# A change to a kernel

A Trainium2 kernel in raw Bass. Each change is traced through the code before it is run; then its result is given, and at the end why.

## The inputs

From the reference program:

~~~python
kernel_name = 'mk_adj_preln_d4_adj_512_2d96b9'
~~~

The reference program's inputs, by name, type and shape:

~~~text
x: float32 [3327, 512]
adj: int32 [3327, 3327]
L0_gnn_W_self: float32 [512, 512]
L0_gnn_b_self: float32 [512]
L0_gnn_W_nb: float32 [512, 512]
L0_gnn_b_nb: float32 [512]
L0_gnn_W_comb: float32 [1024, 512]
L0_gnn_b_comb: float32 [512]
L1_gnn_W: float32 [8, 512, 64]
L1_gnn_a: float32 [8, 128]
L2_gnn_W: float32 [4, 128, 128]
L2_gnn_a: float32 [4, 256]
L3_gnn_W: float32 [512, 512]
L3_gnn_a1: float32 [512]
L3_gnn_a2: float32 [512]
~~~

## The kernel

This version passes the check below. Parts that the changes do not touch are left out, as marked.

~~~python
import concourse.bass as bass
from concourse import mybir
from contextlib import ExitStack
N, D, P = 3327, 512, 128
NT = 26
LAST = N - (NT - 1) * P
NEG = -9000000000000000.0
HEADS = [1, 8, 4, 1]
FP32 = mybir.dt.float32
I32 = mybir.dt.int32
BF16 = mybir.dt.bfloat16
FP16 = mybir.dt.float16
U32 = mybir.dt.uint32
ALU = mybir.AluOpType
ACT = mybir.ActivationFunctionType
AX = mybir.AxisListType
NK = 16
LROW = 20
NSEG = 5
SEG = 666
PART = SEG + 8
HALF = 256
ROW = 2 * HALF + 8
WIDE = 2 * HALF + 16
LOW = -1e30
GUESS = float(0x5F3759DF - (1 << 30) - (1 << 22))
TILES_WITH = [26, 25, 21, 16, 11, 7, 4, 2, 1, 1, 1, 1, 1, 1, 1]
SLOTS = [sum(t < n for n in TILES_WITH) for t in range(NT)]
TOTAL = sum(SLOTS)
ORDER = [23, 24, 21, 22, 19, 20, 17, 18, 16, 25, 14, 15, 12, 13, 11, 9, 10, 7, 8, 5, 6, 4, 0, 1, 2, 3]
FIRST = [sum(SLOTS[t] for t in ORDER[:s]) for s in range(NT + 1)]
NS = 32
FIRST_XV = 14
NX = 5
PAIRS = {1: 0, 2: 0, 3: 0, 4: 1, 5: 2, 6: 2, 7: 3, 8: 3, 15: 6}
def units(l, t):
    pairs = PAIRS[SLOTS[t]] if l == 1 else 0
    return [(2 * k, 2) for k in range(pairs)] + [(k, 1) for k in range(2 * pairs, SLOTS[t])]
def aided(l, t):
    return {15: 4, 8: 2, 7: 2, 6: 1, 5: 1, 4: 1}.get(SLOTS[t], 0) if l == 2 else 0
def aided_ahead(l, s):
    return sum(aided(i, t) for i in range(1, l + 1) for t in (ORDER if i < l else ORDER[:s]))
def units_ahead(l, s):
    return sum(len(units(i, t)) for i in range(1, l + 1) for t in (ORDER if i < l else ORDER[:s]))
def halvings(n):
    steps = []
    while n > 1:
        steps.append((n, min(n // 2, 2)))
        n -= steps[-1][1]
    return steps
class Signals(dict):
    def __init__(self, nc, ctx, prefix):
        super().__init__()
        self.nc, self.ctx, self.prefix = nc, ctx, prefix
    def __missing__(self, name):
        self[name] = self.ctx.enter_context(self.nc.semaphore(self.prefix + name))
        return self[name]
class Steps:
    def __init__(self, e, sem):
        self.e, self.sem, self.n = e, sem, 0
    def __call__(self, instruction):
        instruction.then_inc(self.sem, 1)
        self.n += 1
    def wait(self):
        if self.n:
            self.e.wait_ge(self.sem, self.n)
def rows(t):
    return min(P, N - t * P)
def pieces(t):
    return [(0, P)] if t < NT - 1 else [(0, 112), (112, LAST)]
def places():
    base, before, held, at = {}, {}, [None] * NS, 0
    for l in range(4):
        for s, t in enumerate(ORDER):
            if at + SLOTS[t] > NS:
                at = 0
            base[l, s] = at
            for k in range(SLOTS[t]):
                before[l, s, k] = held[at]
                held[at] = (l, s, k)
                at += 1
    return base, before
def dense(nc, ctx, g, dr):
    f, WE, st, ident = g["f"], g["WE"], g["small"], g["ident"]
    S = Signals(nc, ctx, "n_")
    ps, ps2 = g["psum"][:, 0, :], g["psum"][:, 1, :]
    brow, ones = g["brow"], g["ones"]
    hT = f(0, 4 * N).rearrange("p (k n) -> p k n", n=N)
    WH = f(13312, NT * D).rearrange("p (t o) -> p t o", o=D)
    base = 13312 * 2
    DB, U = f(base, N), f(base + 3328, N)
    ADJ = f(base + 6656, N).bitcast(I32)
    V = f(base + 9984, N)
    PT = f(base + 13312, NT * P).rearrange("p (t i) -> p t i", i=P)
    WDB = f(base + 13312, 4 * P).rearrange("p (k i) -> p k i", i=P)
    assert base + 13312 + NT * P <= g["arena_words"]
    XT, YT, VT, H, HT, BI = (f(base + D * k, D) for k in range(6))
    W = f(base + 3328, 4 * D).rearrange("p (k o) -> p k o", k=4)
    W2 = f(base + 3328 + 4 * D, 4 * D).rearrange("p (k o) -> p k o", k=4)
    columns = [(j, min(D, N - j)) for j in range(0, N, D)]
    groups = [(c, [(j, min(P, N - j * P)) for j in range(c, min(c + 4, NT))]) for c in range(0, NT, 4)]
    def got(e, name):
        e.wait_ge(S[name], 1)
        e.sem_clear(S[name])
    def step(e, name, instruction):
        instruction.then_inc(S[name], 1)
        e.wait_ge(S[name], 1)
        e.sem_clear(S[name])
    def sync(e):
        def at(i):
            return bass.ds(nc.s_assert_within(i * P - ((i + 7) >> 5), 0, N - P, skip_runtime_bounds_check_because="i < 26"), P)
        def move(dst, src, **how):
            e.dma_start(dst, src, **how).then_inc(S["moved"], 16)
            e.wait_ge(S["moved"], 16)
            e.sem_clear(S["moved"])
        def add_rows(l, i):
            move(XT, (dr["x"] if l <= 1 else dr["XS"][l - 2])[at(i), :])
            if l:
                move(YT, dr["Y"][at(i), :])
            if l == 1:
                move(VT, dr["V"][at(i), :])
            e.sem_inc(S["vector_turn"], 1)
            if l:
                got(e, "sync_turn")
                move((dr["out"] if l == 4 else dr["XS"][l - 1])[at(i), :], XT)
                if l < 4:
                    e.sem_inc(S["vector_turn"], 1)
        for l in range(4):
            NH, F = HEADS[l], D // HEADS[l]
# ... lines 130 to 166 left out
    def tensor(e):
        def product(w, n):
            for k in range(4):
                last = e.matmul(ps[:, 0:n], HT[:, k * P:(k + 1) * P], w(k), start=k == 0, stop=k == 3)
            return last
        for l in range(4):
            NH, F = HEADS[l], D // HEADS[l]
# ... lines 174 to 206 left out
    def vector(e):
        def v(instruction):
            step(e, "v_step", instruction)
# ... lines 210 to 225 left out
        for l in range(4):
            NH, F = HEADS[l], D // HEADS[l]
# ... lines 228 to 249 left out
            for h in range(NH):
                if l:
                    got(e, "vector_turn")
                    e.tensor_copy(WDB, WE[:, l - 1, :, h:h + 1].broadcast_to([P, 4, P])).then_inc(S["tensor_turn"], 1)
                    for q, (j, n) in enumerate(columns):
                        got(e, "vector_turn")
                        after = "tensor_turn" if q < len(columns) - 1 else "sync_turn"
                        e.tensor_copy(DB[:, j:j + n], ps[:, 0:n]).then_inc(S[after], 1)
                with e.Fori(0, NT):
# ... lines 259 to 274 left out
                    for c, js in groups:
                        got(e, "vector_turn")
                        full = [j for j, n in js if n == P]
                        last = e.tensor_copy(PT[:, c:c + len(full), :], ps[:, 0:len(full) * P].rearrange("p (t i) -> p t i", i=P))
                        for j, n in js[len(full):]:
                            last = e.tensor_copy(PT[0:n, j, :], ps[0:n, (j - c) * P:(j - c + 1) * P])
                        last.then_inc(S["tensor_turn"], 1)
# ... lines 282 to 285 left out
    def scalar(e):
        for l in range(4):
            with e.Fori(0, NT):
                if l == 3:
                    got(e, "scalar_turn")
                    e.activation(VT, VT, ACT.Exp).then_inc(S["vector_turn"], 1)
                got(e, "scalar_turn")
                e.activation(H, XT, ACT.Relu, bias=st[:, 9:10], scale=st[:, 8:9]).then_inc(S["tensor_turn"], 1)
            for h in range(HEADS[l] if l else 0):
                with e.Fori(0, NT):
                    got(e, "scalar_turn")
                    e.activation(U, U, ACT.Exp, bias=st[:, 11:12], accum_out=st[:, 10:11]).then_inc(S["vector_turn"], 1)
    return dict(sync=sync, tensor=tensor, vector=vector, scalar=scalar)
def edges(nc, ctx, g, dr):
    f, psum = g["f"], g["psum"]
    ident, WE = g["ident"], g["WE"]
    S = Signals(nc, ctx, "s_")
    g["flag_set"] = S["flag"]
    at = [0]
    def take(n, shape=None, dt=None):
        v = f(at[0], n)
        at[0] += n
        if dt is not None:
            v = v.bitcast(dt)
        return v if shape is None else v.rearrange(shape[0], **shape[1])
    by_tile = lambda n: ("p (t c) -> p t c", dict(t=NT))
    X = take(NT * D, ("p (t o) -> p t o", dict(o=D)))
    WLF = [take(4 * WIDE) for _ in range(2)]
    W0 = [w[:, 0:4 * D].rearrange("p (k o) -> p k o", k=4) for w in WLF]
    WL = [w.rearrange("p (k a o) -> p k a o", k=4, a=2) for w in WLF]
    R = take(NT * LROW, by_tile(LROW))
    lists_at = at[0]
    LR = take(NT * LROW, by_tile(LROW))
    IDX, IDP, NID = take(NT * NK, by_tile(NK), U32), take(NT * NK, by_tile(NK), U32), take(NT, None, U32)
    EMPTY = take(NT * NK, by_tile(NK))
    assert at[0] - lists_at >= NSEG * PART // 2
    MARK = [f(lists_at, NSEG * PART // 2).bitcast(FP16)]
    SM = take(2 * NT * 8, ("p (a t h) -> p a t h", dict(a=2, h=8)))
    COUNT, FOUND, DEG, RDEG, CAP = (take(NT) for _ in range(5))
    HS = take(4 * NT, ("p (k t) -> p k t", dict(k=4)))
    B3, ones16 = take(HALF, None, BF16), take(P // 2, None, BF16)
    UPPER = take(P)
    NCL = NK + 1
    CLASS = take(NCL)
    KIND, AHEAD, ONES = take(NCL * NT), take(NCL * NT + 1), take(NCL * NT)
    RANK, RANK8 = take(NT), take(NT * 8, ("p (t c) -> p t c", dict(c=8)))
    RANKI, TILEI, TILEF, ADDR = take(NT, None, I32), take(NT, None, I32), take(NT), take(NT, None, U32)
    PICK, COLUMN, CAND2, tmp16 = take(NSEG * 8, None, U32), take(NSEG * 8), take(NSEG * 8), take(NK)
    START, EIGHT = take(NSEG), take(4, None, FP16)
    ST6, MV = take(NT * 6, ("p (t c) -> p t c", dict(c=6))), take(NT * 2, ("p (t c) -> p t c", dict(c=2)))
    RS, NM, HV, TT = take(NT), take(NT), take(NT), take(NT)
    hsum, mrow, fl, LONE = take(4), take(ROW), take(5), take(NT - 1)
    small = [take(20) for _ in range(2)]
    HH = [take(D) for _ in range(2)]
    H, SQ = HH
    HT = [take(D, ("p (k i) -> p k i", dict(k=4))) for _ in range(2)]
    WO = [take(WIDE) for _ in range(2)]
    ring = at[0]
    GB = take(NS * WIDE, ("p (n o) -> p n o", dict(o=WIDE)))
    after = at[0]
# ... lines 346 to 349 left out
    ADJ = [take(NSEG * SEG)]
    TO = [WO[0][:, 0:D], WO[1][:, 0:D], take(D), take(D)]
    PARTS = [v[0:1, 0:HALF].bitcast(BF16) for v in (KIND, AHEAD, take(HALF))]
    assert at[0] <= after
    at[0] = after
    AB = [f(after + D * n, D) for n in range(6)]
    ADJ = [take(NSEG * SEG), take(NSEG * SEG), ADJ[0]]
    assert at[0] <= g["arena_words"], at[0]
    at[0] = after
    XV = [take(2 * D) for _ in range(NX)]
    E = [take(NK * 8) for _ in range(2)]
    most, rden = take(16), take(16)
    ROWS = WO + [v[:, 0:WIDE] for v in XV[0:2]]
    Y = [take(D) for _ in range(2)]
# ... lines 364 to 368 left out
    p_num = [psum[:, 2, :], psum[:, 3, :], psum[:, 0, :]]
    p_wh, p_sc = [psum[:, b:b + 2, 0:HALF + 8] for b in (6, 4)], psum[:, 5, 0:16]
    first = [(1.7, ("turn", 0))] + [(3.5, ("mix", 0, k)) for k in range(4)] + [(3.5, ("bias", 0))]
    second = [(1.7, ("turn", 1))] + [(3.5, ("mix", 1, k)) for k in range(4)] + [(4.4, ("bias", 1))]
    own_work = [(1.95, ("own", t, part)) for t in range(NT) for part in range(2)]
    work = first + own_work[:8] + second + own_work[8:]
    total, spent = sum(w for w, _ in work), 0.0
    JOBS = [[] for _ in range(NT + 1)]
# ... lines 377 to 380 left out
    BANKS = [("turn", 0), ("mix", 0), ("turn", 1), ("mix", 1), ("turn", 3)]
    GROUPS = [(0, 5), (5, 13), (13, NT)]
    NORMS = {2: 0, 4: 1, 10: 2}
    BASE, BEFORE = places()
    SETS, SET_OF, at_set = {}, {}, 0
    for l in (1, 2, 3):
        s = 0
        while s < NT:
            t, n = ORDER[s], SLOTS[ORDER[s]]
            c = 2 if ORDER[s + 1:s + 2] == [t + 1] and SLOTS[t + 1] == n and BASE[l, s + 1] == BASE[l, s] + n else 1
            for i in range(c):
                SET_OF[l, s + i] = (at_set, i, c)
            SETS[at_set] = (l, s, c)
            at_set, s = at_set + 1, s + c
    XV_AFTER = [next(r for r in range(max(s, FIRST_XV), NT) if r == NT - 1
                     or NT * (FIRST[r + 1] - FIRST[FIRST_XV]) >= (s - 2) * (TOTAL - FIRST[FIRST_XV])) for s in range(NT)]
    STEP_OF_LAST = ORDER.index(NT - 1)
    SETUP = dict(ident=2, xpad=3, mark=9, eight=10, start=11, id=13, upper=15, mrow=20, ones=21, we=22, ones16=23, classes=24, line=25,
                 sm=26, cap=26 + len(set(SLOTS)))
    def bank(kind, which, k):
        return 4 * BANKS.index((kind, which)) + k
    def wait_pieces(e, name, t, n):
        e.wait_ge(S[name + "_0"], 16 * n)
        if t == NT - 1:
            e.wait_ge(S[name + "_1"], 16)
    def start_pieces(e, name, t, dst, src):
        for q, (a, b) in enumerate(pieces(t)):
            e.dma_start(dst(a, b), src(a, b)).then_inc(S[f"{name}_{q}"], 16)
    def wait_gather(e, l, s):
        e.wait_ge(S[f"gather{s % 8}"], 16 * (l * sum(SLOTS[t] for t in ORDER[s % 8::8]) + sum(SLOTS[t] for t in ORDER[s % 8:s + 1:8])))
    def wait_used(e, l, s, k):
        n = FIRST[s] + k + 1
        if l == 0:
            e.wait_ge(S["added"], adds_ahead(s + 1))
        elif l < 3:
            e.wait_ge(S["summed"], units_ahead(l, s) + max(i for i, (first, _) in enumerate(units(l, ORDER[s])) if first <= k) + 1)
        else:
            e.wait_ge(S["blended"], n)
    def adds_ahead(s):
        return sum(max(len(halvings(SLOTS[t])), 1) for t in ORDER[:s])
    def wait_num_read(e, l, s):
        if l < 3:
            e.wait_ge(S["x_new"], l * NT + s + 1)
        else:
            e.wait_ge(S["y"], s + 1)
    def ht_of(m, t):
        return HT[m % 2] if m >= NT else X[:, t, :].rearrange("p (k i) -> p k i", k=4)
    def wait_out(e, name, t):
        n, last = (4, NT - 1) if name == "tout" else (2, STEP_OF_LAST)
        e.wait_ge(S[f"{name}{t % n}_0"], 16 * (t // n + 1))
        if t == last:
            e.wait_ge(S[f"{name}{t % n}_1"], 16)
    def wait_products(e, m):
        if m < NT:
            e.wait_ge(S["own_self"], m + 1)
        else:
            e.wait_ge(S["proj"], m - NT + 1)
    def row_buffer(l, s):
        return WO[s % 2] if l == 0 else ROWS[s % 4]
    def wait_stored(e, l, s):
        e.wait_ge(S[f"stored{s % 4}"], 16 * (l * len(range(s % 4, NT, 4)) + s // 4 + 1))
        if s == STEP_OF_LAST:
            e.wait_ge(S["stored_end"], 16 * (l + 1))
    def halves(v):
        return v.rearrange("p (a o) -> p a o", a=2)
    def sync(e):
        def load_adj(t):
            if t >= 3:
                e.wait_ge(S["mark"], t - 2)
            if t == NT - 1:
                e.wait_ge(S["adjpad"], 1)
            buf = ADJ[t % 3].bitcast(I32)
            start_pieces(e, f"adj{t % 3}", t, lambda a, b: buf[a:b, 0:N], lambda a, b: dr["adj"][t * P + a:t * P + b, :])
        def load_x(k):
            a, b = GROUPS[k]
            b = min(b, NT - 1)
            e.dma_start(X[:, a:b, :], dr["x"][a * P:b * P, :].rearrange("(t p) o -> p t o", p=P)).then_inc(S[f"x{k}"], 16)
            if k == 2:
                e.wait_ge(S["setup"], SETUP["xpad"])
                t = NT - 1
                start_pieces(e, "xc", t, lambda a, b: X[a:b, t, :], lambda a, b: dr["x"][t * P + a:t * P + b, :])
        def wl(i):
            e.wait_ge(S[("own_nb", "own_self")[i]], NT)
            e.wait_ge(S[f"pw{i}"], 16)
            e.wait_ge(S[f"pw{i + 2}"], 16)
            src = dr["PW"][i + 2].rearrange("p (k a o) -> p k a o", k=4, a=2)
            for a in range(2):
                e.dma_start(WL[i][:, :, a, 0:HALF], src[:, :, a, :]).then_inc(S[f"wl{i}"], 16)
        e.dma_start(g["brow"][0:1, 1, :], dr["b_comb"].rearrange("(a n) -> a n", a=1)).then_inc(S["bcomb"], 16)
        load_adj(0)
# ... lines 471 to 488 left out
        for n in range(6):
            l, s = divmod(n, 2)
            l, NH = l + 1, HEADS[l + 1]
            F = D // NH
            if l < 3:
# ... lines 494 to 520 left out
        for l in range(4):
# ... lines 522 to 534 left out
            elif l == 2:
                e.wait_ge(S["hsum"], 3)
                e.dma_start(dr["T"][3][N, 0:D].rearrange("(k p) -> p k", p=P), hsum, allow_slow_non_contiguous=True).then_inc(S["mean_out"], 16)
                e.dma_start(dr["T"][3][N:N + 1, D:ROW], mrow[0:1, HALF:HALF + 8]).then_inc(S["mean_out"], 16)
        for k in range(5):
            e.wait_ge(S[f"pw{k}"], 16)
        e.wait_ge(S["pb_out"], 16)
        e.wait_ge(S["out"], 16 * NT)
    def tensor(e):
        def prep_bank(n, fn):
            if n >= 2:
                e.wait_ge(S["bank_out"], n - 1)
            for c in range(3):
                fn(p_prep[n % 2], c)
            fn(p_prep[n % 2], 3).then_inc(S["bank_in"], 1)
        def turn(which):
            src = PA
            e.wait_ge(S["w3" if which == 3 else f"pa{which}"], 16)
            e.wait_ge(S["setup"], SETUP["ident"])
            for k in range(4):
                prep_bank(bank("turn", which, k),
                          lambda to, c: e.transpose(to[:, c * P:(c + 1) * P], src[:, c, k * P:(k + 1) * P], ident))
        def mix(which, k):
            w = (PB, S2)[which]
            e.wait_ge(S["bank_out"], bank("turn", which, 3) + 1)
            e.wait_ge(S[f"pb{which}"], 16)
            prep_bank(bank("mix", which, k),
                      lambda to, c: e.matmul(to, S1[:, c, k * P:(k + 1) * P], w[:, c, :], start=c == 0, stop=c == 3))
        def bias(which):
            w = (PB, S2)[which]
            e.wait_ge(S[f"bcol{which}"], 16)
            e.wait_ge(S[f"pb{which}"], 16)
            for c in range(4):
                last = e.matmul(p_bias[0:1, :], g["bcol"][:, c:c + 1], w[:, c, :], start=which == 0 and c == 0, stop=False)
            last.then_inc(S["bias_mm"], 1)
            if which:
                e.wait_ge(S["bcomb"], 16)
                e.wait_ge(S["setup"], SETUP["ones"])
                e.matmul(p_bias[0:1, :], g["ones"][0:1, 0:1], g["brow"][0:1, 1, :], start=False, stop=True).then_inc(S["bias_sum"], 1)
        def turn_rows(src, n, m):
            to = p_rows[m % 2] if m < NT else p_t
            if m >= NT:
                e.wait_ge(S["ht"], 4 * m)
            elif m >= 2:
                e.wait_ge(S["ht"], 4 * (m - 1))
            for k in range(4):
                last = e.transpose(to[:, k * P:k * P + n], src[0:n, k * P:(k + 1) * P], ident[0:n, 0:n])
            last.then_inc(S["tr"], 1)
        def node_tr(t, m, src=None):
            e.wait_ge(S["h"], m + 1)
            turn_rows((HH[m % 2] if m < NT else H) if src is None else src, rows(t), m)
        def own(t, part):
            n = rows(t)
            if t == 0 and part == 0:
                node_tr(0, 0)
                node_tr(1, 1)
                e.wait_ge(S["bank_out"], bank("mix", 0, 3) + 1)
            if part == 0:
                e.wait_ge(S["ht"], 4 * (t + 1))
                if t >= 2:
                    e.wait_ge(S["own_row"], t - 1)
            for k in (2 * part, 2 * part + 1):
                last = e.matmul(p_own[t % 2][0:n, :], ht_of(t, t)[:, k, 0:n], W0[0][:, k, :], start=k == 0, stop=k == 3)
            if part:
                last.then_inc(S["own_nb"], 1)
            elif t + 2 < NT:
# ... lines 601 to 616 left out
        def do(job):
            if job[0] == "turn":
                turn(job[1])
            elif job[0] == "mix":
                mix(job[1], job[2])
            elif job[0] == "bias":
                bias(job[1])
            else:
                own(job[1], job[2])
# ... lines 626 to 652 left out
        def scores_of(s):
            t, m = ORDER[s], 3 * NT + s
            n = rows(t)
            e.wait_ge(S["scored_row"], m - NT)
            for k in range(4):
                e.wait_ge(S["ht"], 4 * m + k + 1)
                last = e.matmul(p_sc[0:n, :], HT[m % 2][:, k, 0:n], WE[:, 2, k, :], start=k == 0, stop=k == 3)
            last.then_inc(S["proj"], 1)
        def sums(l, s, n):
            i, of = l * NT + s, units(l, ORDER[s])
            if n == 0:
                if l == 1 and s < 3:
                    e.wait_ge(S["v_row"], NT)
                    e.wait_ge(S["own_row"], NT)
                else:
                    wait_num_read(e, *(divmod(i - 3, NT) if s >= 3 else (l - 1, NT - 1)))
            mine = len(of) - aided(l, ORDER[s])
            if n < mine:
                e.wait_ge(S["weighed"], units_ahead(l, s) - aided_ahead(l, s) + n + 1)
            else:
                e.wait_ge(S["aided"], aided_ahead(l, s) + n - mine + 1)
            e.matmul(p_num[s % 3].rearrange("p (a o) -> p a o", a=2), ident, halves(GB[:, BASE[l, s] + of[n][0], :])[:, :, 0:HALF],
                     start=n == 0, stop=n == len(of) - 1).then_inc(S["summed"], 1)
        def mean(l):
            e.wait_ge(S["hsum"], l + 1)
            for a in range(2):
                for k in range(4):
                    last = e.matmul(p_t[0:1, a * HALF:(a + 1) * HALF], hsum[:, k:k + 1], WL[l][:, k, a, 0:HALF], start=k == 0, stop=k == 3)
            last.then_inc(S["mean"], 1)
            e.wait_ge(S["mrow"], l + 1)
        node_tr(ORDER[0], NT)
        for s in range(NT):
            for k in range(4):
                products(0, s, k)
                if s + 1 < NT and k == 1:
                    node_tr(ORDER[s + 1], NT + s + 1)
        e.wait_ge(S["fl"], 1)
        e.matmul(p_small[:, 0:1], g["ones"], fl[:, 4:5], start=True, stop=True).then_inc(S["flag_mm"], 1)
        mean(0)
        for l in (1, 2):
            for r in range(1, NT + 4):
                if 0 <= r - 4 < NT and (l == 2 or r - 1 < NT + 1):
                    node_tr(ORDER[r - 4], (l + 1) * NT + r - 4, None if l == 1 else row_buffer(2, r - 4))
                n = len(units(l, ORDER[r - 1])) if r - 1 < NT else 0
                for k in range(max(n, 4)):
                    if k < n:
                        sums(l, r - 1, k)
                    if l == 1 and k < 4 and 0 <= r - 4 < NT:
                        products(l, r - 4, k)
                    if l == 1 and k == 1 and NT + 1 <= r < NT + 3:
                        node_tr(ORDER[r - 3], (l + 1) * NT + r - 3)
                if l == 2 and 0 <= r - 4 < NT:
                    scores_of(r - 4)
            if l == 1:
# ... lines 707 to 721 left out
    def scalar(e):
        def turn(which):
            if which == 1:
                e.wait_ge(S["bank_in"], bank("mix", 0, 3) + 1)
            if which == 3:
                e.wait_ge(S["bank_in"], bank("mix", 1, 3) + 1)
            for k in range(4):
                n = bank("turn", which, k)
                e.wait_ge(S["bank_in"], n + 1)
                e.activation(S1[:, k, :], p_prep[n % 2], ACT.Copy).then_inc(S["bank_out"], 1)
        def mix(which, k):
            n = bank("mix", which, k)
            e.wait_ge(S["bank_in"], n + 1)
            e.activation(W0[which][:, k, :], p_prep[n % 2], ACT.Copy).then_inc(S["bank_out"], 1)
        def bias(which):
            if which:
                e.wait_ge(S["bias_sum"], 1)
                e.activation(g["brow"][0:1, 0, :], p_bias[0:1, :], ACT.Copy).then_inc(S["bias_row"], 1)
        def node_h(to, t, m, scale, shift):
            n = rows(t)
            if m >= NT:
                e.wait_ge(S["tr"], m)
            elif m >= 2:
                e.wait_ge(S["tr"], m - 1)
            e.activation(to[0:n, 0:D], X[0:n, t, :], ACT.Relu, bias=shift[0:n, :], scale=scale[0:n, :]).then_inc(S["h"], 1)
        def first_h(t):
            e.wait_ge(S["ln0"], [a <= t < b for a, b in GROUPS].index(True) + 1)
            node_h(HH[t % 2], t, t, RS[:, t:t + 1], NM[:, t:t + 1])
        def node_ht(t, m, summed=True):
            n = rows(t)
            ht, src = ht_of(m, t), p_rows[m % 2] if m < NT else p_t
            e.wait_ge(S["tr"], m + 1)
            if m >= NT + 2:
                e.wait_ge(S["proj"], m - 2 - NT + 1)
            if not summed:
                e.activation(ht[:, :, 0:n], src.rearrange("p (k i) -> p k i", k=4)[:, :, 0:n], ACT.Copy).then_inc(S["ht"], 4)
                return
            for k in range(4):
                e.activation(ht[:, k, 0:n], p_t[:, k * P:k * P + n], ACT.Copy, accum_out=HS[:, k, t:t + 1]).then_inc(S["ht"], 1)
        def own(t, part):
            n = rows(t)
            if t == 0 and part == 0:
                first_h(0)
                first_h(1)
                node_ht(0, 0, False)
                first_h(2)
                node_ht(1, 1, False)
            if part == 0:
                if t + 2 < NT:
                    node_ht(t + 2, t + 2, False)
                if t + 3 < NT:
                    first_h(t + 3)
                return
            e.wait_ge(S["own_nb"], t + 1)
            if t >= 4:
                wait_out(e, "tout", t - 4)
            e.activation(TO[t % 4][0:n, :], p_own[t % 2][0:n, :], ACT.Copy).then_inc(S["own_row"], 1)
            e.wait_ge(S["own_row"], t + 1)
            start_pieces(e, f"tout{t % 4}", t, lambda a, b: dr["T"][0][t * P + a:t * P + b, 0:D], lambda a, b: TO[t % 4][a:b, :])
        def own_self(s):
            t = ORDER[s]
            n = rows(t)
            e.wait_ge(S["own_self"], s + 1)
            if s < 2:
                wait_out(e, "tout", NT - 2 + s)
            else:
                wait_out(e, "vout", s - 2)
            e.activation(WO[s % 2][0:n, 0:D], p_own[s % 2][0:n, :], ACT.Copy).then_inc(S["v_row"], 1)
            e.wait_ge(S["v_row"], s + 1)
            start_pieces(e, f"vout{s % 2}", t, lambda a, b: dr["XV"][t * P + a:t * P + b, 0:D], lambda a, b: WO[s % 2][a:b, 0:D])
        def mark(t):
            wait_pieces(e, f"adj{t % 3}", t, t // 3 + 1)
            if t >= 3:
                e.wait_ge(S["scan"], t - 2)
            else:
                e.wait_ge(S["setup"], SETUP["mark"])
            e.activation(MARK[t % 3].rearrange("p (s n) -> p s n", s=NSEG)[:, :, 0:SEG], ADJ[t % 3].bitcast(I32).rearrange("p (s n) -> p s n", s=NSEG),
                         ACT.Sign, accum_out=COUNT[:, t:t + 1]).then_inc(S["mark"], 1)
        mark(0)
        turn(0)
        mark(1)
        for k in range(2):
            mix(0, k)
        for t in range(NT + 1):
            if t + 2 < NT:
                mark(t + 2)
            for job in JOBS[t]:
                if job in (("turn", 0), ("mix", 0, 0), ("mix", 0, 1)):
                    continue
                if job[0] == "turn":
                    turn(job[1])
                elif job[0] == "mix":
                    mix(job[1], job[2])
                elif job[0] == "bias":
                    bias(job[1])
                else:
                    own(job[1], job[2])
        def exp(l, s):
            j, i, c = SET_OF[l, s]
            if i:
                return
            w = c * SLOTS[ORDER[s]] * HEADS[l]
            e.wait_ge(S["shifted"], j + 1)
            e.activation(E[j % 2][:, 0:w], E[j % 2][:, 0:w], ACT.Exp).then_inc(S["exp"], 1)
        def wait_row_free(l, s):
            if l == 0 and s < 2:
                wait_out(e, "vout", NT - 2 + s)
            elif l == 0:
                wait_stored(e, l, s - 2)
            elif s >= 4:
                wait_stored(e, l, s - 4)
            elif l == 2:
                wait_stored(e, l - 1, max(i for i in range(NT) if i % 4 == s))
            elif s < 2:
                wait_stored(e, 0, NT - 2 + s)
            else:
                e.wait_ge(S["x_new"], NT)
        def aid(s):
            j, i, c = SET_OF[2, s]
            t = ORDER[s]
            n, NH = SLOTS[t], HEADS[2]
            if aided(2, t):
                e.wait_ge(S["normalized"], j + 1)
            for k in range(n - aided(2, t), n):
                for h in range(NH):
                    part = halves(GB[:, BASE[2, s] + k, :])[:, h // 2, h % 2 * P:h % 2 * P + P]
                    last = e.activation(part, part, ACT.Copy, scale=E[j % 2][:, (i * n + k) * NH + h:(i * n + k) * NH + h + 1])
                last.then_inc(S["aided"], 1)
        def products_out(l, s):
            t = ORDER[s]
            n, buf = rows(t), row_buffer(l, s)
            wait_products(e, (l + 1) * NT + s)
            wait_row_free(l, s)
            e.activation(halves(buf)[0:n, :, :], p_wh[s % 2][0:n, :, :], ACT.Copy).then_inc(S["row"], 1)
            e.activation(SM[0:n, (l + 1) % 2, t, :], p_wh[s % 2][0:n, 1, HALF:HALF + 8], ACT.Copy).then_inc(S["scored_row"], 1)
        def scores_out(s):
            t = ORDER[s]
            n = rows(t)
            wait_products(e, 3 * NT + s)
            e.activation(SM[0:n, 1, t, :], p_sc[0:n, 8:16], ACT.Copy)
            e.activation(row_buffer(2, s)[0:n, D:ROW], p_sc[0:n, 0:8], ACT.Copy).then_inc(S["scored_row"], 1)
        def new_h(l, s):
            m = (l + 1) * NT + s
            e.wait_ge(S["ln"], l * NT + s + 1)
            if l == 2:
                wait_row_free(l, s)
            node_h(row_buffer(2, s) if l == 2 else H, ORDER[s], m, small[m % 2][:, 8:9], small[m % 2][:, 9:10])
        def squares(l, s):
            m = (l + 1) * NT + s
            e.wait_ge(S["centred"], (l - 1) * NT + s + 1)
            e.activation(SQ, X[:, ORDER[s], :], ACT.Square, bias=small[m % 2][:, 6:7], accum_out=small[m % 2][:, 7:8]).then_inc(S["squared"], 1)
        def elu(s):
            e.wait_ge(S["summed"], units_ahead(2, s + 1))
            if s >= 2:
                e.wait_ge(S["x_new"], 2 * NT + s - 1)
            e.activation(Y[s % 2], p_num[s % 3], ACT.Relu, scale=-1.0).then_inc(S["below"], 1)
            e.wait_ge(S["below"], s + 1)
            e.activation(Y[s % 2], Y[s % 2], ACT.Exp, scale=-1.0).then_inc(S["elu"], 1)
        def mean_row(l):
            e.wait_ge(S["mean"], l + 1)
            if l:
                e.wait_ge(S["mean_out"], 16)
            else:
                e.wait_ge(S["zero"], 4 * 16)
            for a in range(2):
                last = e.activation(mrow[0:1, a * (HALF + 8):a * (HALF + 8) + HALF], p_t[0:1, a * HALF:(a + 1) * HALF], ACT.Copy)
            last.then_inc(S["mrow"], 1)
        for s in range(NT):
            own_self(s)
        for l in range(2):
            e.wait_ge(S["own_self"], NT)
            e.wait_ge(S[f"pw{l}"], 16)
            e.wait_ge(S["reduced"], 2 * (l + 1))
            for a in range(2):
                last = e.activation(WL[l][:, :, a, HALF:HALF + 8], WE[:, l, :, 8 * a:8 * a + 8], ACT.Copy)
            last.then_inc(S["we"], 1)
        for r in range(1, NT + 4):
            if 0 <= r - 2 < NT:
                node_ht(ORDER[r - 2], NT + r - 2)
            if 0 <= r - 3 < NT:
                products_out(0, r - 3)
            if r - 1 < NT:
                new_h(0, r - 1)
        mean_row(0)
        for l in (1, 2):
            for r in range(NT + 6):
                if 0 <= r - 3 < NT:
                    squares(l, r - 3)
                if l == 2 and 0 <= r - 2 < NT:
                    elu(r - 2)
                if l == 1 and 0 <= r - 4 < NT:
                    node_ht(ORDER[r - 4], (l + 1) * NT + r - 4)
                if 0 <= r - 5 < NT:
                    if l == 1:
                        products_out(l, r - 5)
                    else:
                        scores_out(r - 5)
                if l == 2 and 0 <= r - 4 < NT:
                    node_ht(ORDER[r - 4], (l + 1) * NT + r - 4)
                if l == 2 and 0 <= r - 1 < NT:
                    aid(r - 1)
                if r < NT:
                    exp(l, r)
                if 0 <= r - 3 < NT:
                    new_h(l, r - 3)
            if l == 1:
                mean_row(1)
        for r in range(1, NT + 2):
            if r - 1 < NT:
                exp(3, r - 1)
            if 0 <= r - 2 < NT:
                node_ht(ORDER[r - 2], 4 * NT + r - 2, False)
    def gpsimd(e):
        setup = Steps(e, S["setup"])
        def memset(to, value):
            setup.wait()
            setup(e.memset(to, value))
        def identity_in(to, op):
            memset(to, 0.0 if op == ALU.not_equal else 1.0)
            fill, pattern, mult = (1.0, [[-1, P]], 1) if op == ALU.not_equal else (0.0, [[1, P]], -1)
            setup.wait()
            setup(e.affine_select(out=to, in_=to, compare_op=op, fill=fill, base=0, pattern=pattern, channel_multiplier=mult))
        def iota(to, pattern, base, mult):
            setup.wait()
            setup(e.iota(to, pattern=pattern, base=base, channel_multiplier=mult, allow_small_or_imprecise_dtypes=True))
        identity_in(ident, ALU.not_equal)
        memset(X[96:P, NT - 1, :], 0.0)
        for m in range(3):
            memset(MARK[m], 1.0)
            memset(ADJ[m][:, N:], 0.0)
        memset(EIGHT, 1.0)
        iota(START, [[SEG, NSEG]], 1, 0)
        memset(R.rearrange("p t c -> p (t c)"), 0.0)
        iota(R[:, :, 17], [[P, NT]], 0, 1)
        identity_in(UPPER, ALU.is_gt)
        memset(mrow, 0.0)
        memset(mrow[0:1, D:ROW], float(N))
        memset(mrow[32:33, D:ROW], float(N + 1))
        memset(mrow[64:65, HALF:HALF + 8], LOW)
        memset(mrow[96:97, D:ROW], LOW)
        memset(g["ones"], 1.0)
        memset(WE.rearrange("p l k h -> p (l k h)"), 0.0)
        memset(ones16, 1.0)
        iota(CLASS, [[-1, NCL]], NK, 0)
        memset(ONES, 1.0)
        memset(SM.rearrange("p a t h -> p (a t h)"), 0.0)
        for n in sorted(set(SLOTS), reverse=True):
            memset(CAP[:, SLOTS.index(n):], float(n))
        assert setup.n == SETUP["cap"]
        e.wait_ge(S["bank_in"], bank("turn", 0, 3) + 1)
        e.dma_start(PA, dr["W_self"].rearrange("(k p) o -> p k o", p=P)).then_inc(S["pa1"], 16)
        e.dma_start(S2, dr["W_comb"][0:D, :].rearrange("(k p) o -> p k o", p=P)).then_inc(S["pb1"], 16)
        e.wait_ge(S["bias_mm"], 1)
        e.dma_start(g["bcol"], dr["b_self"].rearrange("(k p) -> p k", p=P), allow_slow_non_contiguous=True).then_inc(S["bcol1"], 16)
        whole, left = g["brow"][0:1, 0, :], g["brow"][0:1, 1, :]
        split = Steps(e, S["bias_split"])
        e.wait_ge(S["bias_row"], 1)
        split(e.tensor_copy(PARTS[0], whole))
        split.wait()
        split(e.tensor_tensor(left, whole, PARTS[0], ALU.subtract))
        split.wait()
        split(e.tensor_copy(PARTS[1], left))
        split.wait()
        split(e.tensor_tensor(PARTS[2], left, PARTS[1], ALU.subtract))
        split.wait()
        for k in range(3):
            e.dma_start(B3[k:k + 1, :], PARTS[k]).then_inc(S["b3"], 16)
        raw = RAW2.rearrange("p (h o) -> p h o", h=4)
        e.dma_start(raw, dr["W2"].rearrange("h p o -> p h o")).then_inc(S["w2"], 16)
        e.wait_ge(S["bank_in"], bank("turn", 1, 3) + 1)
        e.dma_start(PA, dr["W3"].rearrange("(k p) o -> p k o", p=P)).then_inc(S["w3"], 16)
        e.wait_ge(S["w2"], 16)
        e.wait_ge(S["bank_out"], bank("mix", 0, 3) + 1)
        e.wait_ge(S["bias_mm"], 1)
        quarters = [[(0, 1), (1, -1), (2, -1), (3, -1)], [(1, 1), (0, 1), (3, -1), (2, 1)],
                    [(2, 1), (3, 1), (0, 1), (1, -1)], [(3, 1), (2, -1), (1, 1), (0, 1)]]
        ham = Steps(e, S["hamilton"])
        for q in range(4):
# ... lines 1000 to 1015 left out
        def rows_of(l, s):
            t = ORDER[s]
            if s >= 8:
                wait_used(e, l, s - 8, SLOTS[ORDER[s - 8]] - 1)
            for k in range(SLOTS[t]):
                old = BEFORE[l, s, k]
                if old is not None:
                    wait_used(e, *old)
                e.indirect_dma_start(GB[:, BASE[l, s] + k, 0:ROW], None, dr["T"][l],
                                     bass.IndirectOffsetOnAxis(ap=(IDP if l else IDX)[:, t, k:k + 1], axis=0)).then_inc(S[f"gather{s % 8}"], 16)
        e.wait_ge(S["scan"], NT)
# ... lines 1027 to 1045 left out
        for l in (1, 2, 3):
# ... lines 1047 to 1051 left out
            for s in range(NT + lag):
                if ORDER[s:s + 1] == [NT - 1]:
                    e.wait_ge(S["mean_out"], 16 * (l if l < 3 else 4))
                if s < NT:
                    rows_of(l, s)
                if l == 3 and s >= lag:
                    e.wait_ge(S["y"], s - lag + 1)
                    t = ORDER[s - lag]
                    e.indirect_dma_start(dr["out"], bass.IndirectOffsetOnAxis(ap=NID[:, t:t + 1], axis=0), X[:, t, :], None,
                                         bounds_check=N - 1, oob_is_err=False).then_inc(S["out"], 16)
    def vector(e):
# ... lines 1063 to 1116 left out
        def go(work, n=1):
            for _ in range(n):
                next(work, None)
# ... lines 1120 to 1202 left out
        for l in (1, 2, 3):
# ... lines 1204 to 1207 left out
            NH = HEADS[l]
# ... lines 1209 to 1249 left out
                e.tensor_scalar(st[:, 6:7], st[:, 0:1], -1.0 / D, None, ALU.mult).then_inc(S["centred"], 1)
                yield
                e.wait_ge(S["squared"], (l - 1) * NT + s + 1)
            else:
                ln(e.bn_stats(st[:, 0:6], x))
                yield
                ln.wait()
                ln(e.bn_aggr(st[:, 6:8], st[:, 0:6]))
                yield
            yield from rsqrt(ln, st[:, 8:9], st[:, 7:8], st[:, 13:14], st[:, 14:15], m - 1, 1.0 / D if l else 1.0)
            ln.wait()
            e.scalar_tensor_tensor(st[:, 9:10], st[:, 6:7], 1.0 if l else -1.0, st[:, 8:9], ALU.mult, ALU.mult).then_inc(S["ln"], 1)
            yield
        def mean_h(l):
            e.wait_ge(S["ht"], 4 * (l + 2) * NT)
            if l:
                e.wait_ge(S["mean"], l)
            place(e.tensor_reduce(hsum, HS, AX.X, ALU.add))
            place.wait()
            e.tensor_scalar(hsum, hsum, 1.0 / N, None, ALU.mult).then_inc(S["hsum"], 1)
        def own_added(s):
            t, xv = ORDER[s], XV[s % NX]
            e.wait_ge(S[f"xv{s % NX}"], 16 * (s // NX + 1))
            e.wait_ge(S["added"], adds_ahead(s + 1))
            own(e.scalar_tensor_tensor(X[:, t, :], X[:, t, :], RDEG[:, t:t + 1], xv[:, 0:D], ALU.mult, ALU.add))
            yield
            own.wait()
            e.scalar_tensor_tensor(X[:, t, :], X[:, t, :], 0.0, xv[:, D:2 * D], ALU.max, ALU.add).then_inc(S["x_new"], 1)
            yield
        own = Steps(e, S["own_step"])
        for r in range(NT + 1):
            finished = [s for s in range(NT) if XV_AFTER[s] == r - 1]
            nrm = (step for s in finished for step in norm(0, s))
            for s in finished:
                fin = own_added(s)
                go(fin)
                if s > finished[0]:
                    go(nrm, 3)
                go(fin)
            go(nrm)
            if r < NT:
                t, base = ORDER[r], BASE[0, r]
                wait_gather(e, 0, r)
                e.tensor_copy(IDP[:, t, 0:SLOTS[t]], GB[:, base:base + SLOTS[t], D]).then_inc(S["moved"], 1)
                go(nrm)
                e.wait_ge(S["own_self"], r + 1)
                if SLOTS[t] == 1:
                    added(e.tensor_copy(X[:, t, :], GB[:, base, 0:D]))
                made = [0] * SLOTS[t]
                for n, c in halvings(SLOTS[t]):
                    ready = max(made[n - 2 * c:n])
                    if ready:
                        e.wait_ge(S["added"], ready)
                    into, rest = GB[:, base + n - 2 * c:base + n - c, 0:D], GB[:, base + n - c:base + n, 0:D]
                    added(e.tensor_tensor(X[:, t:t + 1, :] if n == 2 else into, into, rest, ALU.add))
                    made[n - 2 * c:n - c] = [added.n] * c
                    go(nrm, 3 * len(finished))
            go(nrm, 36)
        mean_h(0)
        e.wait_ge(S["flag_mm"], 1)
        e.tensor_scalar(g["flag"], p_small[:, 0:1], 0.5, None, ALU.is_gt).then_inc(S["flag"], 1)
        def weights_of(l, s):
            j, i, c = SET_OF[l, s]
            n, NH = SLOTS[ORDER[s]], HEADS[l]
            return j, i, c, n, NH, E[j % 2][:, 0:c * n * NH].rearrange("p (c k h) -> p c k h", c=c, h=NH)
        def shifted(l, s):
            t = ORDER[s]
            j, i, c, n, NH, u = weights_of(l, s)
            if i:
                return
            at = HALF if l < 3 else D
            d = GB[:, BASE[l, s]:BASE[l, s] + c * n, at:at + NH].rearrange("p (c k) h -> p c k h", c=c)
            top = most[:, 0:c * NH].rearrange("p (c h) -> p c h", c=c)
            for q in range(c):
                wait_gather(e, l, s + q)
            if s == 0:
                e.wait_ge(S["scored_row"], l * NT)
            if l >= 2:
                before, first, steps = SETS[j - 2]
                e.wait_ge(S["aided"], aided_ahead(before, first + steps))
            if l == 3 and SETS[j - 2][0] == 3:
                e.wait_ge(S["blended"], FIRST[SETS[j - 2][1] + SETS[j - 2][2]])
            soft(e.tensor_tensor(u, d, SM[:, l % 2, t:t + c, 0:NH].unsqueeze(2).broadcast_to([P, c, n, NH]), ALU.add))
            yield
            soft.wait()
            soft(e.scalar_tensor_tensor(u, u, 0.2, u, ALU.mult, ALU.max))
            yield
            soft.wait()
            soft(e.tensor_reduce(top, u.rearrange("p c k h -> p c h k"), AX.X, ALU.max))
            yield
            soft.wait()
            e.tensor_tensor(u, u, top.unsqueeze(2).broadcast_to([P, c, n, NH]), ALU.subtract).then_inc(S["shifted"], 1)
            yield
        def normalized(l, s):
            j, i, c, n, NH, u = weights_of(l, s)
            if i:
                return
            den = rden[:, 0:c * NH].rearrange("p (c h) -> p c h", c=c)
            e.wait_ge(S["exp"], j + 1)
            soft(e.tensor_reduce(den, u.rearrange("p c k h -> p c h k"), AX.X, ALU.add))
            yield
            soft.wait()
            soft(e.reciprocal(rden[:, 0:c * NH], rden[:, 0:c * NH]))
            yield
            soft.wait()
            e.tensor_tensor(u, u, den.unsqueeze(2).broadcast_to([P, c, n, NH]), ALU.mult).then_inc(S["normalized"], 1)
            yield
        pair = Steps(e, S["pair_step"])
        def weigh(l, s):
            j, i, _, n, NH, us = weights_of(l, s)
            u = us[:, i]
            def row(k):
                return halves(GB[:, BASE[l, s] + k, :])[:, :, 0:HALF]
            def weighed(k):
                both = row(k).rearrange("p a (h o) -> p a h o", o=D // NH)
                p = u[:, k, :].rearrange("p (a h) -> p a h", a=2).unsqueeze(3).broadcast_to([P, 2, NH // 2, D // NH])
                e.wait_ge(S["normalized"], j + 1)
                return e.tensor_tensor(both, both, p, ALU.mult)
            for k, size in units(l, ORDER[s])[:n - aided(l, ORDER[s])]:
                if size == 1:
                    weighed(k).then_inc(S["weighed"], 1)
                    yield
                else:
                    pair(weighed(k))
                    yield
                    pair(weighed(k + 1))
                    yield
                    pair.wait()
                    e.tensor_tensor(row(k), row(k), row(k + 1), ALU.add).then_inc(S["weighed"], 1)
                    yield
        def finish(l, s):
            x, num, total = X[:, ORDER[s], :], p_num[s % 3], small[((l + 1) * NT + s) % 2][:, 0:1]
            e.wait_ge(S["summed"], units_ahead(l, s + 1))
            if s >= 2:
                e.wait_ge(S["centred"], (l - 1) * NT + s - 1)
            elif l == 2:
                e.wait_ge(S["centred"], NT - 1 + s)
            if l == 1:
                e.scalar_tensor_tensor(x, num, 1.0, x, ALU.mult, ALU.add, accum_out=total).then_inc(S["x_new"], 1)
                yield
                return
            e.wait_ge(S["below"], s + 1)
            soft(e.scalar_tensor_tensor(x, num, 0.0, x, ALU.max, ALU.add))
            yield
            soft.wait()
            e.wait_ge(S["elu"], s + 1)
            e.scalar_tensor_tensor(x, Y[s % 2], -1.0, x, ALU.add, ALU.add, accum_out=total).then_inc(S["x_new"], 1)
            yield
        for l in (1, 2):
            for r in range(NT + 3):
                fin = finish(l, r - 3) if r >= 3 else none
                nrm = norm(l, r - 3) if r >= 3 else none
                sh = shifted(l, r) if r < NT else none
                on = 0 <= r - 1 < NT
                nz = normalized(l, r - 1) if on else none
                go(fin)
                go(nz)
                go(fin)
                go(nz)
                go(nrm)
                go(nz)
                for k, _ in enumerate(weigh(l, r - 1) if on else none):
                    if k:
                        go(nrm, 2)
                        go(sh)
                for _ in range(12):
                    go(nrm)
                    go(sh)
            mean_h(l)
        for r in range(NT + 4):
            sh = shifted(3, r) if r < NT else none
            nz = normalized(3, r - 1) if 0 <= r - 1 < NT else none
            go(nz)
            go(sh)
            go(nz)
            go(sh)
            go(nz)
            if 0 <= r - 1 < NT:
                s = r - 1
                j, i, _, n, NH, us = weights_of(3, s)
                u = us[:, i]
                y, base = Y[s % 2], BASE[3, s]
                e.wait_ge(S["normalized"], j + 1)
                if s >= 2:
                    e.wait_ge(S["tr"], 4 * NT + s - 1)
                else:
                    e.wait_ge(S["x_new"], 3 * NT)
                for k in range(n):
                    if k:
                        blend.wait()
                        blend(e.scalar_tensor_tensor(y, GB[:, base + k, 0:D], u[:, k, :], y, ALU.mult, ALU.add))
                    else:
                        blend(e.tensor_scalar(y, GB[:, base, 0:D], u[:, 0, :], None, ALU.mult))
                    go(sh)
            if 0 <= r - 3 < NT:
                s = r - 3
# ... lines 1446 to 1451 left out
_W = {"W_self": "L0_gnn_W_self", "b_self": "L0_gnn_b_self", "W_nb": "L0_gnn_W_nb", "b_nb": "L0_gnn_b_nb",
      "W_comb": "L0_gnn_W_comb", "b_comb": "L0_gnn_b_comb", "W1": "L1_gnn_W", "a1": "L1_gnn_a",
      "W2": "L2_gnn_W", "a2": "L2_gnn_a", "W3": "L3_gnn_W", "a30": "L3_gnn_a1", "a31": "L3_gnn_a2"}
def program(nc, ins, out):
    dr = {k: ins[v] for k, v in _W.items()}
    dr.update(x=ins["x"], adj=ins["adj"], out=out)
    with ExitStack() as ctx:
        def scratch(name, shape):
            return nc.dram_tensor(name, shape, FP32, kind="Internal").ap()
# ... lines 1461 to 1472 left out
        arena = ctx.enter_context(nc.sbuf_tensor("arena", [P, words], FP32))
        misc = ctx.enter_context(nc.sbuf_tensor("misc", [P, 1536], FP32))
        flag = ctx.enter_context(nc.sbuf_tensor("flag", [P, 1], I32))
        psum = ctx.enter_context(nc.psum_tensor("psum", [P, 8, D], FP32))
        def f(o, n):
            return arena[:, o:o + n]
# ... lines 1479 to 1484 left out
        all_out = ctx.enter_context(nc.semaphore("all_out"))
        def both(name):
            def emit(e):
                sparse[name](e)
                if name == "sync":
                    e.sem_inc(all_out, 1)
                e.wait_ge(g["flag_set"], 1)
                full = e.value_load(g["flag"][0:1, 0:1], min_val=0, max_val=1)
                with e.If(full == 1):
                    e.wait_ge(all_out, 1)
                    general[name](e)
            return emit
# ... lines 1497 to 1502 left out
_INS = ["x", "adj", *_W.values()]
def kernel(**inputs):
# ... lines 1505 to 1510 left out
    for name in _INS:
        a = _np.ascontiguousarray(inputs[name])
        arrays[f"in_{name}"] = a
        args[name] = nc.dram_tensor(f"in_{name}", a.shape, _mybir.dt.from_np(a.dtype), kind="ExternalInput").ap()
    out = nc.dram_tensor("out_0", (N, D), _mybir.dt.float32, kind="ExternalOutput").ap()
# ... lines 1516 to 1519 left out
~~~

## The check

Each version is built for the chip and then run in the instruction-level simulator with its race detector on. The run must end, and the outputs must be finite and agree with the reference within bounds. A version can fail by a data race, a semaphore race, a deadlock, NaN or inf, wrong values, a read of memory that it has not written, or a refusal by the build. The simulator fills memory that was never written with NaN and refuses most reads of bytes that still belong to an earlier tile.

## Change 1, to the kernel above

~~~diff
--- before.py
+++ after.py
@@ -32,12 +32,12 @@
 NS = 32
 FIRST_XV = 14
 NX = 5
-PAIRS = {1: 0, 2: 0, 3: 0, 4: 1, 5: 2, 6: 2, 7: 3, 8: 3, 15: 6}
+PAIRS = {1: 0, 2: 1, 3: 1, 4: 1, 5: 2, 6: 2, 7: 3, 8: 3, 15: 6}
 def units(l, t):
     pairs = PAIRS[SLOTS[t]] if l == 1 else 0
     return [(2 * k, 2) for k in range(pairs)] + [(k, 1) for k in range(2 * pairs, SLOTS[t])]
 def aided(l, t):
-    return {15: 4, 8: 2, 7: 2, 6: 1, 5: 1, 4: 1}.get(SLOTS[t], 0) if l == 2 else 0
+    return {1: {15: 3, 8: 2, 7: 1, 6: 1, 5: 1, 4: 1}, 2: {15: 4, 8: 2, 7: 2, 6: 1, 5: 1, 4: 1}}.get(l, {}).get(SLOTS[t], 0)
 def aided_ahead(l, s):
     return sum(aided(i, t) for i in range(1, l + 1) for t in (ORDER if i < l else ORDER[:s]))
 def units_ahead(l, s):
@@ -836,15 +836,16 @@
                 wait_stored(e, 0, NT - 2 + s)
             else:
                 e.wait_ge(S["x_new"], NT)
-        def aid(s):
-            j, i, c = SET_OF[2, s]
+        def aid(l, s):
+            j, i, c = SET_OF[l, s]
             t = ORDER[s]
-            n, NH = SLOTS[t], HEADS[2]
-            if aided(2, t):
+            n, NH = SLOTS[t], HEADS[l]
+            F = D // NH
+            if aided(l, t):
                 e.wait_ge(S["normalized"], j + 1)
-            for k in range(n - aided(2, t), n):
+            for k in range(n - aided(l, t), n):
                 for h in range(NH):
-                    part = halves(GB[:, BASE[2, s] + k, :])[:, h // 2, h % 2 * P:h % 2 * P + P]
+                    part = halves(GB[:, BASE[l, s] + k, :])[:, h * F // HALF, h * F % HALF:h * F % HALF + F]
                     last = e.activation(part, part, ACT.Copy, scale=E[j % 2][:, (i * n + k) * NH + h:(i * n + k) * NH + h + 1])
                 last.then_inc(S["aided"], 1)
         def products_out(l, s):
@@ -918,8 +919,8 @@
                         scores_out(r - 5)
                 if l == 2 and 0 <= r - 4 < NT:
                     node_ht(ORDER[r - 4], (l + 1) * NT + r - 4)
-                if l == 2 and 0 <= r - 1 < NT:
-                    aid(r - 1)
+                if 0 <= r - 1 < NT:
+                    aid(l, r - 1)
                 if r < NT:
                     exp(l, r)
                 if 0 <= r - 3 < NT:
@@ -1324,7 +1325,7 @@
                 wait_gather(e, l, s + q)
             if s == 0:
                 e.wait_ge(S["scored_row"], l * NT)
-            if l >= 2:
+            if j >= 2:
                 before, first, steps = SETS[j - 2]
                 e.wait_ge(S["aided"], aided_ahead(before, first + steps))
             if l == 3 and SETS[j - 2][0] == 3:
@@ -1365,7 +1366,8 @@
                 p = u[:, k, :].rearrange("p (a h) -> p a h", a=2).unsqueeze(3).broadcast_to([P, 2, NH // 2, D // NH])
                 e.wait_ge(S["normalized"], j + 1)
                 return e.tensor_tensor(both, both, p, ALU.mult)
-            for k, size in units(l, ORDER[s])[:n - aided(l, ORDER[s])]:
+            of = units(l, ORDER[s])
+            for k, size in of[:len(of) - aided(l, ORDER[s])]:
                 if size == 1:
                     weighed(k).then_inc(S["weighed"], 1)
                     yield
~~~

### Trace

1. The hunks in order.
 - `PAIRS`: 2 and 3 slots now give one pair at l = 1. This alters `units`, hence the counts of `summed` and `weighed`.
 - `aided`: l = 1 now gives {15: 3, 8: 2, 7: 1, 6: 1, 5: 1, 4: 1}; l = 2 is unchanged. This alters `aided_ahead`.
 - `aid(l, s)`: ScalarE scales rows of `GB` in place at either layer, reading `E[j % 2]` and incrementing `aided`.
 - The ScalarE loop calls `aid(l, r - 1)` for both layers.
 - `shifted`: the wait on `aided` now applies from `j >= 2`.
 - `weigh`: the slice is cut by `len(of)` instead of `n`.

2. Slots by tile, from `TILES_WITH`: t0 15, t1 8, t2-3 7, t4-6 6, t7-10 5, t11-15 4, t16-20 3, t21-24 2, t25 1. Units at l = 1:
 - 15: six pairs and rows 12, 13, 14 (9 units).
 - 8: three pairs and rows 6, 7 (5).
 - 7: three pairs and row 6 (4).
 - 6: two pairs and rows 4, 5 (4).
 - 5: two pairs and row 4 (3).
 - 4: one pair and rows 2, 3 (3).
 - 3: one pair and row 2 (2).
 - 2: one pair (1).
 - 1: row 0 (1).

 The layer has 9+5+8+12+12+15+10+4+1 = 76 units.

3. Can an aided row fall inside a pair, so that ScalarE and VectorE both scale it? `aid` takes rows `range(n - aided(l, t), n)`: 12-14 of 15, 6-7 of 8, 6 of 7, 5 of 6, 4 of 5, 3 of 4. All are single units at the tail of the list. `of[:len(of) - aided(...)]` drops exactly those: 9-3 = 6 pairs for t0, 5-2 = 3 pairs for t1, 4-1 = 3 for the 7s. For 6 it leaves two pairs and row 4. Each row is scaled once.

4. Do the PE waits match? In `sums`, `mine = len(of) - aided(...)`. For t0 at l = 1 `mine` is 6. Units 0..5 wait `weighed` at `units_ahead - aided_ahead + n + 1`, and VectorE posts one `weighed` per kept unit. Units 6..8 wait `aided` at `aided_ahead + 1..3`, and `aid` posts once per row, on the last head. ScalarE is strict FIFO, as the Trainium skill's PSUM page says, and the increment fires at completion of that last activation. Aided rows of l = 1 total 3+2+2+3+4+5 = 19. At l = 2 both formulas start from 76 units and 19 aided, and `weighed` has then been posted 57 times. The counts agree.

5. Is the address right for eight heads? `F` = 64. `h * F // HALF` is 0 for h 0..3 and 1 for h 4..7; `h * F % HALF` is 0, 64, 128, 192. `weighed` views the row as `p a (h o)` with o = 64 and weights as `(a h)`, so head 5 is a = 1, columns 64..127 in both. The halves are 264 words and `ROW` = 520 words are gathered, covering 264+256. Columns 256..263 of half 0, the scores read by `shifted`, are untouched. At l = 2, F = 128 gives `h // 2` and `h % 2 * 128` as before. The scale column `(i*n+k)*NH+h` peaks at 119 for t0 and 111 for the set of t2 and t3, inside `NK * 8` = 128. A per-partition fp32 scale in SBUF is a form that the ScalarE page allows.

6. Is the aided row landed and are its weights final before ScalarE reads? `aid` waits `normalized` at `j + 1`. That increment follows on VectorE the `wait_gather` for every `q` of the set and the wait on `exp`, and sits on the instruction writing `u`. For the second step of a set, the same `normalized` covers both steps. VectorE's concurrent weighing touches other rows. The question closes on `e.wait_ge(S["normalized"], j + 1)`.

7. Can VectorE refill `E[j % 2]` while ScalarE still reads it at l = 1? Set j writes the buffer of j-2. With `if j >= 2`, `shifted` waits `aided_ahead(before, first + steps)`, the full count through set j-2. Sets 0 and 1 have no earlier aiding, so skipping the wait there loses nothing; `SETS[j - 2]` is never indexed negatively. The first two sets of l = 2 look back to l = 1 sets and wait up to 19. At l = 3, `aided(3, t)` is 0, so the total stays constant. The old guard would have left l = 1 without this wait; the new one covers it.

8. Can a gather overwrite a row early? `wait_used` for l = 1 and 2 waits `summed` at the index of the last unit whose first row is ≤ k. With two slots, k = 0 and 1 both map to unit 0, so the wait is `units_ahead + 1`. That matmul waited `weighed`, posted by the pair's add, which read both rows. For an aided row the matmul waited `aided`. Both orders are transitive.

9. Is the new pair for 2 and 3 slots ordered? Rows k and k+1 go through `pair(...)`, then `pair.wait()`, then the add with its own `weighed` increment. This meets the VectorE page's demand for a semaphore on a same-engine read after write. For two slots the matmul has start and stop both true, with one unit. `p_num` reuse is still guarded at n = 0.

10. Does the new ScalarE work make a cycle at l = 1? Take r = 10.
 - ScalarE does squares(7), node_ht(6), products_out(5), aid(9), exp(10), new_h(7).
 - aid(9) needs `normalized` from VectorE iteration 10, ahead of its weighing; that needs exp(9) from ScalarE iteration 9.
 - node_ht(6) needs the transpose opening PE iteration 10, hence sums(8) of iteration 9, hence aid(8) of ScalarE iteration 9.
 - products_out(5) needs PE iteration 9.
 - VectorE's shifted(10) waits at most for aid(8), ScalarE iteration 9.
 - sums(9) on the PE blocks until aid(9), while products(6), interleaved behind it, needs node_ht(6), which ScalarE issues before aid(9).

 All edges lead to earlier work.

11. The ends: at r = 1, tile 23 has no aided row, so `aid` waits for nothing. At r = 26, aid(25) is tile 3 with one row. ScalarE reaches it after node_ht(22), transposed at the start of PE iteration 26, and products_out(21), from iteration 25. sums(25) follows in PE iteration 26. The PE's early transposes begin at r = 27, after that. `squares` and `new_h` for later steps come after it too.

12. Could fewer yields in `weigh` leave `nrm` unfinished? For t0 the yields fall from 21 to 18, and for 4 slots from 5 to 4. The one-slot step, with no weigh-driven `go(nrm, 2)`, is unchanged and remains the minimum. The trailing loop of 12 also drains `sh`, which has four steps. Part of `norm` and `rsqrt` is left out, but no step falls below that existing minimum.

13. Memory and PSUM layout do not change, and no new name lacks a writer. The omitted PE lines after l = 1 are not judged. The riskiest new access is ScalarE's reading of `E[j % 2]` at l = 1 beside VectorE's refill two sets later; `if j >= 2:` with its `aided` wait closes it. No fault was found, so the forecast is a pass.

Verdict before the run: it passes the check (chance of passing: 92 in 100).

### Result

The version passed the check.

## Why change 1 passed

A near version deadlocked:

~~~text
DeadlockException: Deadlock detected!
simulate(): machine quiescent with 6 timeline(s) still parked — deadlock:
  The program has branches, so an instruction said to be still to come may never run.
  Core 0: DVE is stuck at I-9980 (EventSemaphore, just before kernel.py:1333): s_aided (Sem179) is 41 and must be >= 43. Everything found on this core that adds to it has run; ACT I-13731 (Activation, kernel.py:849) is the last in program order.
[cut]
~~~

From that version to this one:

~~~diff
--- before.py
+++ after.py
@@ -38,5 +38,5 @@
     return [(2 * k, 2) for k in range(pairs)] + [(k, 1) for k in range(2 * pairs, SLOTS[t])]
 def aided(l, t):
-    return ({15: 3, 8: 2, 7: 1, 6: 1, 5: 1, 4: 1} if l == 1 else {15: 4, 8: 2, 7: 2, 6: 1, 5: 1, 4: 1}).get(SLOTS[t], 0)
+    return {1: {15: 3, 8: 2, 7: 1, 6: 1, 5: 1, 4: 1}, 2: {15: 4, 8: 2, 7: 2, 6: 1, 5: 1, 4: 1}}.get(l, {}).get(SLOTS[t], 0)
 def aided_ahead(l, s):
     return sum(aided(i, t) for i in range(1, l + 1) for t in (ORDER if i < l else ORDER[:s]))
~~~

The easiest break is layer 3. `shifted` runs for l = 3 too, and now waits `e.wait_ge(S["aided"], aided_ahead(before, first + steps))` under `if j >= 2:`, while ScalarE calls `aid(l, r - 1)` only inside `for l in (1, 2)`. The count asked for must therefore stop growing after layer 2.

The line that keeps this is `.get(l, {}).get(SLOTS[t], 0)`: any layer but 1 and 2 gives 0. Layer 1 posts 19 and layer 2 posts 4+2+4+3+4+5 = 22, so 41 is the final total and every layer-3 wait asks for at most 41.

The near version's `else` branch gave layer 3 the layer-2 table. Its message says `s_aided` "is 41 and must be >= 43" and that everything adding to it has run. By the printed tables, the first layer-3 set with aided rows is tiles 14 and 15, one row each: 41 + 2 = 43. The wait likely belongs to `shifted` for tile 11, two sets later; the message does not name the tile.

The deciding rule comes from the code: a wait's count may include only increments that are issued. The message confirms it. On layer 1, the `j >= 2` wait also orders ScalarE's reads of `E[j % 2]` before VectorE's refill; a version without it was not run.

On a chip. No chip run of this version is shown, and a pass in the simulator leaves that open.

The trace in hindsight. The forecast was right. Step 7 decided it: "At l = 3, `aided(3, t)` is 0, so the total stays constant", the very point where the near version failed.

Step 5 is false in "111 for the set of t2 and t3": with `places()`, tile 2 has base 23 and tile 3 base 0, so they form no set. The next peak after 119 is 95, for tiles 5 and 6.

Step 10 is false in "sums(9) on the PE blocks until aid(9)" and "aid(9) needs `normalized`": `ORDER[9]` is tile 25, one slot, no aided row, so neither wait occurs. Its "hence aid(8) of ScalarE iteration 9" is false in the same way: `ORDER[8]` is tile 16, three slots, no aided row, so sums(8) does not wait on `aided`. Aiding starts at s = 10.

Step 12 rested partly on the left-out parts of `norm` and `rsqrt`; the pass settles that doubt for the simulator.

To carry over. When a per-layer count helper is extended to another layer, evaluate it for each layer that any wait passes to it, and compare the total with the increments actually issued, including a layer where the work is not done.
